# A change to a kernel

A Trainium2 kernel in raw Bass. Each change is traced through the code before it is run; then its result is given, and at the end why.

## The inputs

From the reference program:

~~~python
kernel_name = 'mk_adaln_d1_jaxref_r8_4e1b55'
~~~

The reference program's inputs, by name, type and shape:

~~~text
L0_attn_x: float32 [1, 1024, 512]
L0_attn_wq: float32 [512, 4096]
L0_attn_wk: float32 [512, 1024]
L0_attn_wv: float32 [512, 1024]
L0_attn_wo: float32 [4096, 512]
L0_ffn_W: float32 [512, 512]
L0_ffn_b: float32 [512]
L0_ffn_A: float32 [64, 512]
L0_ffn_B: float32 [512, 64]
L0_ffn_gate_w: float32 [4, 512]
L0_ffn_gate_b: float32 [4]
L0_c: float32 [1, 512]
L0_wmod: float32 [512, 3072]
~~~

## The kernel

This version passes the check below. Parts that the changes do not touch are left out, as marked.

~~~python
from contextlib import ExitStack
import numpy as np
import concourse.bass as bass
from concourse import mybir
from concourse.alu_op_type import AluOpType as ALU
ACT = mybir.ActivationFunctionType
AX_X = mybir.AxisListType.X
F32 = mybir.dt.float32
F32R = mybir.dt.float32r
P = 128
T = 1024
NT = T // P
D = 512
KC = D // P
HEADS, KV_HEADS, HD = 32, 8, 128
GROUPS = KV_HEADS
R = HEADS // KV_HEADS
HALF = 512
# ... lines 19 to 21 left out
RANKS = (8, 16, 32, 64)
NR = len(RANKS)
MAX_R = RANKS[-1]
AG = MAX_R + NR
# ... lines 26 to 39 left out
def causal_mask():
    m = np.zeros((P, T), np.float32)
    m[:, T - P:] = np.where(np.arange(P)[None, :] > np.arange(P)[:, None], MASKED, 0.0)
# ... lines 43 to 61 stand in the diff
    return [range(0, min(i, 3) + 1)] + ([range(4, i + 1)] if i >= 4 else [])
class Numbers:
# ... lines 64 to 70 stand in the diff
            if g:
                self.back(3, g - 1, first=False)
# ... lines 73 to 80 left out
    def step(self, kind, name, g):
        self.count[kind] += 1
        self.of[kind, name, g] = self.count[kind]
    def job(self, job, g):
        what, which, ahead = job
        self.step("a", (what, which), g + ahead)
        if what in "qk":
            self.step("r", (what, which), g + ahead)
    def banks(self, h, i, g):
        for part in range(len(parts(i))):
            self.step("t", (h, i, part), g)
    def front(self, h, g, first):
        before = (h - 1, g) if h else (R - 1, g - 1)
        self.step("s", (h, 0), g)
# ... lines 95 to 137 stand in the diff
        self.job(("pvb", 3, 0), g)
        for t in range(4, NT):
            self.job(("wo", t, 0), g)
    def value(self, kind, name, at, ahead=0):
        if at.turn is None:
            return self.of.get((kind, name, at.g + ahead))
        base = self.of[kind, name, at.g + ahead]
        for turn in range(GROUPS - 1):
            assert self.of[kind, name, at.g + ahead + turn] == base + self.per[kind] * turn
        return base + at.turn * self.per[kind]
    def slot(self, kind, name, at, ahead=0):
        return (self.of[kind, name, at.g + ahead] - 1) % 2
    def last(self, kind, at, *steps):
        def base(step):
            return self.of.get((kind, step[0], at.g + step[1]), -9) - step[2]
        name, ahead, less = max(steps, key=base)
# ... lines 154 to 169 left out
def need(engine, semaphore, value):
    if value is not None:
        engine.wait_ge(semaphore, value)
def need_apart(engine, passed, *waits):
    for semaphore, n in waits:
        need(engine, semaphore, n)
    engine.sem_inc(passed, 1)
def adaln_block(nc, x, wq, wk, wv, wo, ffn_w, ffn_b, ffn_a, ffn_bb, gate_w, gate_b, c, wmod, out):
    N = Numbers()
# ... lines 179 to 181 left out
    with ExitStack() as ctx:
        sb = lambda name, shape, dt=F32: ctx.enter_context(nc.sbuf_tensor(name, shape, dt))
        sem = lambda name: ctx.enter_context(nc.semaphore(name))
# ... lines 185 to 187 left out
        v_hi, v_lo = sb("v_hi", [P, NT, HD], F32R), sb("v_lo", [P, NT, HD], F32R)
# ... lines 189 to 199 left out
        stage = sb("stage", [P, 2, D])
        qc = sb("qc", [P, 2, HALF])
        qr = sb("qr", [P, 2, HALF])
        vt = sb("vt", [P, T])
# ... lines 204 to 212 left out
        S = ctx.enter_context(nc.psum_tensor("scores", [P, 4, HALF], F32))
        TB = ctx.enter_context(nc.psum_tensor("transposed", [P, 2, HALF], F32))
        ACC = ctx.enter_context(nc.psum_tensor("accumulators", [P, 2, HALF], F32))
        S_flat = S[:].rearrange("p b n -> p (b n)")
        c_in, ident_in, tab_in = sem("c_in"), sem("ident_in"), sem("tab_in")
        x_in = [sem(f"x_in{t}") for t in range(NT)]
        mod_in = sem("mod_in")
        stage_in = [sem("stage_in0"), sem("stage_in1")]
        silu_done_exp, silu_done, y_zero = sem("silu_done_exp"), sem("silu_done"), sem("y_zero")
        ln_stat, ln_std, ln_inv, xn_done = sem("ln_stat"), sem("ln_std"), sem("ln_inv"), sem("xn_done")
        xt_full, h_f32, h_hi_done, h_done = sem("xt_full"), sem("h_f32"), sem("h_hi_done"), sem("h_done")
        zeroed = sem("zeroed")
        s_full, s_masked, s_exp, s_inv, s_norm = (sem(n) for n in ("s_full", "s_masked", "s_exp", "s_inv", "s_norm"))
        t_full, t_hi, t_lo = sem("t_full"), sem("t_hi"), sem("t_lo")
        a_full, a_hi, a_swapped, a_taken = sem("a_full"), sem("a_hi"), sem("a_swapped"), sem("a_taken")
        r_sin, r_sum, r_hi, r_lo = sem("r_sin"), sem("r_sum"), sem("r_hi"), sem("r_lo")
        w_hi, w_lo = sem("w_hi"), sem("w_lo")
        vec = sem("vec")
        dve_passed, pool_passed = sem("dve_passed"), sem("pool_passed")
        f_in, f_x = sem("f_in"), [sem(f"x_back{s}") for s in range(4)]
        f_ga, f_x2, f_stat, f_std, f_xn = (sem(n) for n in ("f_ga", "f_x2", "f_stat", "f_std", "f_xn"))
        f_tr, f_aff, f_affv, f_hi, f_lo = (sem(n) for n in ("f_tr", "f_aff", "f_affv", "f_hi", "f_lo"))
        f_gate, f_ffn, f_smax, f_exp, f_tm = (sem(n) for n in ("f_gate", "f_ffn", "f_smax", "f_exp", "f_tm"))
        f_tmt, f_tmhi, f_tmlo, f_full = (sem(n) for n in ("f_tmt", "f_tmhi", "f_tmlo", "f_full"))
        f_sum, f_gb, f_out, stored = (sem(n) for n in ("f_sum", "f_gb", "f_out", "stored"))
        b_in = sem("b_in")
# ... lines 239 to 249 left out
        SCORES_BEFORE = {0: (1, 6), 1: (1, 6), 2: (1, 7), 3: (1, 7), 4: (0, 1), 5: (0, 3), 6: (0, 4), 7: (0, 5)}
# ... lines 251 to 261 left out
        def pt_row(j, half, hi):
            if half == 0:
                i0 = min(j, 2)
                buf, at = (pa_hi if hi else pa_lo), 3 * j + i0
                return i0 * P, buf[:, at:at + 4 - i0, :].rearrange("p a b -> p (a b)")
            buf = pb_hi if hi else pb_lo
            if j < 4:
                return 0, buf[:, 4 * j:4 * j + 4, :].rearrange("p a b -> p (a b)")
            i0 = min(j - 4, 2)
            at = 16 + 3 * (j - 4) + i0
            return i0 * P, buf[:, at:at + 4 - i0, :].rearrange("p a b -> p (a b)")
        def x_tile(t):
            return (qc, qr)[t // 2][:, t % 2, :] if t < 4 else p_large[:, (t - 4) // 2, (t % 2) * D:(t % 2 + 1) * D]
        def f32(ap):
            return ap.bitcast(F32)
# ... lines 277 to 283 stand in the diff
            if what in W_GROUP:
                base = len(W_FIRST) + W_GROUP.index(what) + 1 + W_PER * (at.g + ahead)
# ... lines 286 to 290 left out
        def w_slot(what, at, ahead=0):
            return (w_number(what, Group(at.g), ahead) - 1) % 2
        def stage_count(what, at, ahead=0):
# ... lines 294 to 298 left out
        fw_hi, fw_lo = h_hi[:, :, 0:D], h_lo[:, :, 0:D]
# ... lines 300 to 306 left out
        fb_in = stage[:, 1, 0:KC * MAX_R].rearrange("p (k n) -> p k n", k=KC)
# ... lines 308 to 314 left out
        G7 = Group(GROUPS - 1)
        block = ctx.enter_context(nc.Block())
        @block.sync
        def _(sp):
# ... lines 319 to 328 left out
            def load(what, at, ahead=0):
# ... lines 330 to 335 left out
                else:
                    w, per = weights[kind]
                    src = w.rearrange("(k p) n -> p k n", p=P)[:, :, bass.ds(((at.index + ahead) * per + r) * HD, HD)]
                    dst = stage[:, s, :].rearrange("p (k n) -> p k n", k=KC)
                sp.dma_start(dst, src).then_inc(stage_in[s], 16)
            g0 = Group(0)
# ... lines 342 to 349 stand in the diff
            sp.wait_ge(a_full, N.value("a", ("mod", 1), g0))
            sp.dma_start(mod_w[:, :, 0:D], wmod_v[:, :, 2 * D:3 * D]).then_inc(mod_in, 16)
            sp.dma_start(mod_w[:, :, D:2 * D], wmod_v[:, :, 5 * D:6 * D]).then_inc(mod_in, 16)
            for what in W_GROUP[1:]:
                load(what, g0)
            with sp.Fori(0, GROUPS - 1) as turn:
# ... lines 356 to 358 left out
                for what in W_GROUP:
                    load(what, at)
            sp.wait_ge(r_sum, N.value("r", ("q", (3, 1)), G7))
            sp.wait_ge(a_taken, N.value("a", ("q", (3, 1)), G7))
            sp.dma_start(fw_in, ffn_w.rearrange("(o p) i -> p o i", p=P)).then_inc(f_in, 16)
            sp.wait_ge(w_lo, w_number(("wo", 3), G7))
            sp.dma_start(stage[0:MAX_R, 0, :], ffn_a).then_inc(f_in, 16)
            sp.dma_start(stage[MAX_R:AG, 0, :], gate_w).then_inc(f_in, 16)
            sp.dma_start(fb_in, ffn_bb.rearrange("(k p) r -> p k r", p=P)).then_inc(f_in, 16)
            sp.dma_start(gate_bb[:], gate_b.rearrange("(o r) -> o r", o=1).to_broadcast([P, NR])).then_inc(b_in, 16)
            sp.wait_ge(r_lo, N.value("r", ("q", (3, 1)), G7))
            for t in range(NT):
                if t >= 4:
                    sp.wait_ge(f_x2, t - 3)
                sp.dma_start(x_again(t), x_v[t]).then_inc(f_x[t % 4], 16)
                if t == 3:
                    sp.wait_ge(s_masked, N.value("s", (3, 7), G7))
                    sp.dma_start(ffn_bias, ffn_b.rearrange("(o n) -> o n", o=1).to_broadcast([P, D])).then_inc(b_in, 16)
            for t in range(NT):
                sp.wait_ge(f_out, t + 1)
                sp.dma_start(out[0].rearrange("(t p) d -> t p d", p=P)[t], y[:, t, :]).then_inc(stored, 16)
            sp.wait_ge(stored, 16 * NT)
        @block.tensor
        def _(pe):
            def scores(h, i, at):
                back, tile = SCORES_BEFORE[i]
                hb, ahead = (h, 0) if not back else before(h, at)
# ... lines 386 to 390 left out
                for n in PIECES[i]:
                    for k, (a, b) in enumerate(((q_hi, k_hi), (q_hi, k_lo), (q_lo, k_hi))):
                        mm = nc.tensor.matmul(S_flat[:, c0 + key:c0 + key + n], a[:, i * P:(i + 1) * P],
                                              b[:, key:key + n], start=(k == 0), stop=(k == 2))
                    key += n
                mm.then_inc(s_full, 1)
            def transposes(h, i, at, ahead=0):
                need(pe, s_norm, N.value("s", (h, i), at, ahead))
                for part, js in enumerate(parts(i)):
                    name = (h, i, part)
                    b = N.slot("t", name, at, ahead)
                    need(pe, t_lo, back_of(N.value("t", name, at, ahead), 2))
                    for j in js:
                        mm = nc.tensor.transpose(TB[:, b, (j % 4) * P:(j % 4 + 1) * P], row(i)[:, j * P:(j + 1) * P], ident[:])
                    mm.then_inc(t_full, 1)
            def bank_free(name, at, ahead):
                need(pe, a_taken, back_of(N.value("a", name, at, ahead), 2))
# ... lines 408 to 421 stand in the diff
                head, half = which if kind == "q" else (0, which)
                bank_free(name, at, ahead)
                pe.wait_ge(w_lo, w_number((kind, head), at, ahead))
                w, w_rest = {"q": (wq_hi, wq_lo), "k": (wk_hi, wk_lo), "v": (wv_hi, wv_lo)}[kind]
                acc = ACC[:, N.slot("a", name, at, ahead), :]
                n = 0
                for a, b in ((w, h_hi), (w, h_lo), (w_rest, h_hi)):
                    for k in range(KC):
                        mm = nc.tensor.matmul(acc, a[:, k, :], b[:, k, half * HALF:(half + 1) * HALF],
                                              start=(n == 0), stop=(n == 3 * KC - 1))
                        n += 1
                mm.then_inc(a_full, 1)
            def project_out(t, at, ahead):
# ... lines 435 to 463 left out
            def value_transposes(half, at):
# ... lines 465 to 468 left out
                for j in range(4):
                    c0 = half * HALF + j * P
                    mm = nc.tensor.transpose(TB[:, b, j * P:(j + 1) * P], vt[:, c0:c0 + P], ident[:])
                mm.then_inc(t_full, 1)
            def fill(h, place, at):
                for what, which, ahead in fillers(h, place, at.first):
                    if what == "wo":
                        project_out(which, at, ahead)
                    elif what == "mod":
                        modulation(which, at)
                    else:
                        project((what, which), at, ahead)
            def front(h, at):
                hb, ahead = before(h, at)
# ... lines 483 to 514 stand in the diff
                for k in range(KC):
                    if k == 0:
# ... lines 517 to 519 left out
                    for t in range(4):
                        mm = nc.tensor.transpose(S[:, k, t * P:(t + 1) * P],
                                                 x_tile(4 * half + t)[:, k * P:(k + 1) * P], ident[:])
                    mm.then_inc(xt_full, 1)
# ... lines 524 to 526 left out
            project(("k", 0), g0)
# ... lines 528 to 533 stand in the diff
            front(R - 1, g0)
            with pe.Fori(0, GROUPS - 1) as turn:
                at = Group(1, turn)
                back(R - 1, Group(0, turn))
                for h in range(R - 1):
                    front(h, at)
                    back(h, at)
                front(R - 1, at)
            def tail_bank(name):
# ... lines 543 to 554 stand in the diff
            mm.then_inc(t_full, 1)
            bank = tail_bank(("B", 0))
            for o in range(KC):
                mm = nc.tensor.transpose(bank[0:MAX_R, o * P:(o + 1) * P], fb_in[:, o, :], ident[:])
            mm.then_inc(t_full, 1)
            transposes(3, 4, G7)
# ... lines 561 to 574 stand in the diff
                if t == 0:
# ... lines 576 to 579 left out
                for k in range(KC):
                    mm = nc.tensor.transpose(S[:, 2 + s, k * P:(k + 1) * P], xn2(s)[:, k * P:(k + 1) * P], ident[:])
                mm.then_inc(f_tr, 1)
            def feed(t):
# ... lines 584 to 598 left out
                for a, b in ((h2_hi(s), fw_hi), (h2_hi(s), fw_lo), (h2_lo(s), fw_hi)):
                    for k in range(KC):
                        mm = nc.tensor.matmul(S[:, s, :], a[:, k, :], b[:, k, :], start=(n == 0), stop=False)
                        n += 1
                mm.then_inc(f_ffn, 1)
            def low_rank(t):
                s = t % 2
                pe.wait_ge(f_tm, t + 1)
                nc.tensor.transpose(TB[0:MAX_R, s, 2 * P:3 * P], tm(s), ident[:]).then_inc(f_tmt, 1)
                pe.wait_ge(f_tmlo, t + 1)
                for n, (a, b) in enumerate(((tm_hi(s), fb_hi), (tm_hi(s), fb_lo), (tm_lo(s), fb_hi))):
# ... lines 610 to 617 stand in the diff
                    low_rank(t - 1)
                if t < NT:
                    feed(t)
        @block.scalar
        def _(act):
            def exp(h, i, at):
                need(act, s_masked, N.value("s", (h, i), at))
                nc.scalar.activation(row(i), row(i), ACT.Exp, bias=negmax[:, i:i + 1], scale=-1.0,
                                     accum_out=rowsum[:, i:i + 1]).then_inc(s_exp, 1)
            def transposed_hi(h, i, at, ahead=0):
                for part, js in enumerate(parts(i)):
                    name = (h, i, part)
                    need(act, t_full, N.value("t", name, at, ahead))
                    src = TB[:, N.slot("t", name, at, ahead), 0:len(js) * P].rearrange("p (a b) -> p a b", b=P)
                    nc.scalar.activation(pt_of(i, part, True), src, ACT.Copy).then_inc(t_hi, 1)
# ... lines 633 to 642 left out
            def swap_halves(name, at, ahead=0):
                need(act, a_full, N.value("a", name, at, ahead))
                need(act, r_sum, back_of(N.value("r", name, at, ahead), 2))
                acc = ACC[:, N.slot("a", name, at, ahead), :]
                dst = qr[:, N.slot("r", name, at, ahead), :]
                nc.scalar.activation(dst[0:HD // 2, :], acc[HD // 2:HD, :], ACT.Copy)
                nc.scalar.activation(dst[HD // 2:HD, :], acc[0:HD // 2, :], ACT.Copy).then_inc(a_swapped, 1)
            def rotated_hi(name, at, ahead=0):
                kind, which = name
                need(act, r_sum, N.value("r", name, at, ahead))
                if kind == "k" and which == 0:
                    need(act, s_full, N.value("s", (R - 1, 7), at, ahead - 1))
                dst, half = (q_hi, which[1]) if kind == "q" else (k_hi, which)
                nc.scalar.activation(dst[:, half * HALF:(half + 1) * HALF], qc[:, N.slot("r", name, at, ahead), :],
                                     ACT.Copy).then_inc(r_hi, 1)
            def split_hi(what, at, ahead=0):
# ... lines 659 to 665 left out
                need(act, a_full, N.value("a", last_use[0], at, last_use[1]))
# ... lines 667 to 674 stand in the diff
                hb, ahead = before(h, at)
                exp(h, 0, at)
                exp(h, 1, at)
# ... lines 678 to 682 left out
                if h or not at.first:
                    rotated_hi(("q", (h, 1)), at)
                if h == 0:
# ... lines 686 to 726 stand in the diff
                nc.scalar.activation(rstd[:, 4 * half:4 * half + 4], rstd[:, 4 * half:4 * half + 4],
# ... lines 728 to 743 stand in the diff
            front(R - 1, g0)
            with act.Fori(0, GROUPS - 1) as turn:
                at = Group(1, turn)
                back(R - 1, Group(0, turn))
                for h in range(R - 1):
                    front(h, at)
                    back(h, at)
                front(R - 1, at)
# ... lines 752 to 759 stand in the diff
            transposed_hi(3, 4, G7)
            exp(3, 6, G7)
# ... lines 762 to 793 left out
        def _(dve):
# ... lines 795 to 810 left out
            def inverse(h, i, at):
                need(dve, s_exp, N.value("s", (h, i), at))
                nc.vector.reciprocal(rowinv[:, i:i + 1], rowsum[:, i:i + 1]).then_inc(s_inv, 1)
            def transposed_lo(h, i, at, ahead=0):
                for part, js in enumerate(parts(i)):
                    name = (h, i, part)
                    need(dve, t_hi, N.value("t", name, at, ahead))
                    src = TB[:, N.slot("t", name, at, ahead), 0:len(js) * P].rearrange("p (a b) -> p a b", b=P)
                    nc.vector.tensor_tensor(pt_of(i, part, False), src, f32(pt_of(i, part, True)),
                                            ALU.subtract).then_inc(t_lo, 1)
# ... lines 821 to 826 left out
            def output_lo(h, half, at, ahead=0):
# ... lines 828 to 832 left out
                nc.vector.tensor_tensor(o_lo[:, h, cols], ACC[:, N.slot("a", name, at, ahead), :],
                                        f32(o_hi[:, h, cols]), ALU.subtract).then_inc(a_taken, 1)
            def times_cos(name, at, ahead=0):
                kind, which = name
# ... lines 837 to 839 left out
                nc.vector.tensor_tensor(qc[:, N.slot("r", name, at, ahead), :], ACC[:, N.slot("a", name, at, ahead), :],
                                        trig[:, 0, half * HALF:(half + 1) * HALF], ALU.mult).then_inc(a_taken, 1)
            def rotated_lo(name, at, ahead=0):
                kind, which = name
                half = which[1] if kind == "q" else which
                cols = slice(half * HALF, (half + 1) * HALF)
                hi, lo = (q_hi, q_lo) if kind == "q" else (k_hi, k_lo)
# ... lines 847 to 857 stand in the diff
                dve.wait_ge(y_zero, 1)
                need(dve, a_taken, back_of(N.value("a", name, at, ahead), 2))
                nc.vector.tensor_tensor(y[:, t, :], ACC[:, N.slot("a", name, at, ahead), :], y[:, t, :],
                                        ALU.add).then_inc(a_taken, 1)
            def split_lo(what, at, ahead=0):
                kind, r = what
                s = w_slot(what, at, ahead)
                dve.wait_ge(w_hi, w_number(what, at, ahead))
                hi, lo = {"q": (wq_hi, wq_lo), "k": (wk_hi, wk_lo), "v": (wv_hi, wv_lo), "wo": (wo_hi, wo_lo)}[kind]
                if kind == "wo":
                    hi, lo = hi[:, r, :], lo[:, r, :]
                else:
                    hi, lo = hi[:].rearrange("p k n -> p (k n)"), lo[:].rearrange("p k n -> p (k n)")
                nc.vector.tensor_tensor(lo, stage[:, s, :], f32(hi), ALU.subtract).then_inc(w_lo, 1)
            def take_modulation(m, at):
                name = ("mod", m)
                dve.wait_ge(a_full, N.value("a", name, at))
                acc = ACC[:, N.slot("a", name, at), :]
                if m < 2:
                    nc.vector.tensor_copy(modc[:, 2 * m, :], acc[:, 0:KC])
                    link(nc.vector.tensor_scalar(modc[:, 2 * m + 1, :], acc[:, KC:2 * KC], 1.0, None, ALU.add))
                    nc.vector.engine_nop().then_inc(a_taken, 1)
                else:
                    gate = (ga_b, gb_b)[m - 2]
                    link(nc.vector.tensor_scalar(gate[:], acc, 0.0, 2.0, ALU.is_ge, ALU.mult))
                    link(nc.vector.scalar_tensor_tensor(out=acc, in0=gate[:], scalar=-1.0, in1=acc, op0=ALU.add,
                                                        op1=ALU.mult))
# ... lines 885 to 896 stand in the diff
                        if which == 2:
                            dve.wait_ge(t_full, N.value("t", ("v", 1), at))
# ... lines 899 to 903 left out
                        take_modulation(which, at)
            def front(h, at):
# ... lines 906 to 966 stand in the diff
                    link(nc.vector.bn_stats(stats[:, t, :], x_tile(t)))
# ... lines 968 to 999 left out
            dve.wait_ge(tab_in, 32)
# ... lines 1001 to 1010 stand in the diff
            front(R - 1, g0)
            with dve.Fori(0, GROUPS - 1) as turn:
                at = Group(1, turn)
                back(R - 1, Group(0, turn))
                for h in range(R - 1):
                    front(h, at)
                    back(h, at)
                front(R - 1, at)
# ... lines 1019 to 1040 stand in the diff
            output_lo(3, 1, G7)
            def second_norm(t):
                s = t % 2
                dve.wait_ge(f_x2, t + 1)
                link(nc.vector.bn_stats(stats[:, t, :], y[:, t, :]))
                link(nc.vector.bn_aggr(mv[:, t, :], stats[:, t, :]))
# ... lines 1047 to 1051 left out
                else:
                    dve.wait_ge(t_full, N.value("t", (3, 3, 0), G7))
# ... lines 1054 to 1089 left out
            def low_rank_lo(t):
                s = t % 2
                dve.wait_ge(f_tmhi, t + 1)
                nc.vector.tensor_tensor(tm_lo(s), TB[0:MAX_R, s, 2 * P:3 * P], f32(tm_hi(s)), ALU.subtract).then_inc(f_tmlo, 1)
            def result(t):
                s = t % 2
                dve.wait_ge(f_full, t + 1)
                nc.vector.tensor_tensor(f_tmp(s), S[:, s, :], ffn_bias, ALU.add).then_inc(f_sum, 1)
                dve.wait_ge(f_sum, t + 1)
                link(nc.vector.tensor_tensor(f_tmp(s), f_tmp(s), gb_b[:], ALU.mult))
                nc.vector.tensor_tensor(y[:, t, :], y[:, t, :], f_tmp(s), ALU.add).then_inc(f_out, 1)
            for t in range(NT + 1):
                if t + 4 < NT:
                    add_output(t + 4, G7, 0)
                if t < NT:
                    second_norm(t)
                    second_h(t)
                if t >= 1:
                    low_rank_lo(t - 1)
                if t < NT:
# ... lines 1110 to 1113 left out
        def _(pool):
            def normalise(h, i, at):
                need_apart(pool, pool_passed, (s_inv, N.value("s", (h, i), at)))
                nc.gpsimd.tensor_scalar(row(i), row(i), rowinv[:, i:i + 1], 1.0, ALU.mult, ALU.mult).then_inc(s_norm, 1)
            def rotate(name, at, ahead=0):
                kind, which = name
# ... lines 1120 to 1126 left out
                need(pool, a_taken, N.value("a", name, at, ahead))
                nc.gpsimd.tensor_tensor(qc[:, s, :], qc[:, s, :], qr[:, s, :], ALU.add).then_inc(r_sum, 1)
# ... lines 1129 to 1147 stand in the diff
            g0 = Group(0)
# ... lines 1149 to 1152 left out
            for h in range(R - 1):
                front(h, g0)
                if h == 1:
                    pool.wait_ge(a_full, N.value("a", ("mod", 3), g0))
# ... lines 1157 to 1159 left out
            with pool.Fori(0, GROUPS - 1) as turn:
                at = Group(1, turn)
                back(R - 1, Group(0, turn))
                for h in range(R - 1):
# ... lines 1164 to 1171 stand in the diff
                pool.wait_ge(f_ga, t + 1)
                pool.wait_ge(f_x[t % 4], 16 * (t // 4 + 1))
# ... lines 1174 to 1196 left out
~~~

## The check

Each version is built for the chip and then run in the instruction-level simulator with its race detector on. The run must end, and the outputs must be finite and agree with the reference within bounds. A version can fail by a data race, a semaphore race, a deadlock, NaN or inf, wrong values, a read of memory that it has not written, or a refusal by the build. The simulator fills memory that was never written with NaN and refuses most reads of bytes that still belong to an earlier tile. The race detector takes semaphore waits and drains, with what follows from them, as order. Queue order serves between TensorE's matmuls and transposes, except in the row-tile case below; on another engine it does not order a compute instruction's write after an earlier compute instruction's read, whatever the distance. It also counts as data races, when nothing orders them, two engines on one PSUM bank and 32-partition quadrant, reads included; two matmuls from different row tiles of one tiling mode into one bank and quadrant; and two Pool instructions in which different Q7 cores both read or both write the same 16 partitions, the cores being counted from each operand's start partition. A wait on an engine's compute instruction covers its earlier compute instructions. Most reads of SBUF or PSUM bytes last written under another tensor's name are refused, padding included.

## Change 1, to the kernel above

~~~diff
--- before.py
+++ after.py
@@ -43,19 +43,20 @@
     return m
 def fillers(h, place, first):
     wo = lambda *tiles: [] if first else [("wo", t, -1) for t in tiles]
+    mod = lambda *which: [("mod", m, 0) for m in which] if first else []
     jobs = {
-        (0, 1): [("k", 1, 0), ("v", 0, 0), ("v", 1, 0)],
-        (0, 2): [("mod", 1, 0)] if first else wo(0, 1),
-        (0, 3): wo(2, 3) + [("q", (1, 0), 0)],
-        (0, 4): [("mod", 2, 0), ("mod", 3, 0)] if first else wo(4, 5),
-        (0, 5): [("q", (1, 1), 0)] + wo(6),
+        (0, 1): [("k", 1, 0)],
+        (0, 2): wo(0) + mod(1),
+        (0, 3): wo(1),
+        (0, 4): wo(2, 3) + [("q", (1, 0), 0)],
+        (0, 5): wo(4, 5, 6) + mod(2, 3) + [("q", (1, 1), 0)],
         (1, 1): wo(7),
-        (1, 3): [("q", (2, 0), 0)],
+        (1, 4): [("q", (2, 0), 0)],
         (1, 5): [("q", (2, 1), 0)],
-        (2, 3): [("q", (3, 0), 0)],
+        (2, 4): [("q", (3, 0), 0)],
         (2, 5): [("q", (3, 1), 0)],
-        (3, 4): [("q", (0, 0), 1), ("k", 0, 1)],
-        (3, 5): [("q", (0, 1), 1)],
+        (3, 4): [("q", (0, 0), 1)],
+        (3, 5): [("k", 0, 1), ("q", (0, 1), 1), ("v", 0, 1), ("v", 1, 1)],
     }
     return jobs.get((h, place), [])
 def parts(i):
@@ -64,7 +65,7 @@
     def __init__(self):
         self.count = dict.fromkeys("star", 0)
         self.of = {}
-        for job in (("mod", 0, 0), ("k", 0, 0), ("q", (0, 0), 0), ("q", (0, 1), 0)):
+        for job in (("mod", 0, 0), ("k", 0, 0), ("q", (0, 0), 0), ("q", (0, 1), 0), ("v", 0, 0), ("v", 1, 0)):
             self.job(job, 0)
         marks = []
         for g in range(GROUPS):
@@ -95,43 +96,58 @@
         self.step("s", (h, 1), g)
         for job in fillers(h, 1, first):
             self.job(job, g)
+        self.step("s", (h, 2), g)
         if before[1] >= 0:
             self.banks(before[0], 7, before[1])
-        self.step("s", (h, 2), g)
         self.step("s", (h, 3), g)
         if before[1] >= 0:
             self.job(("pvb", before[0], 0), before[1])
         if h == 0:
             self.step("t", ("v", 0), g)
             self.step("t", ("v", 1), g)
+    def back(self, h, g, first, jobs=fillers):
+        self.step("s", (h, 4), g)
+        for job in jobs(h, 2, first):
+            self.job(job, g)
         self.banks(h, 0, g)
         self.banks(h, 1, g)
-        self.step("s", (h, 4), g)
-        for job in fillers(h, 2, first):
+        self.step("s", (h, 5), g)
+        for job in jobs(h, 3, first):
             self.job(job, g)
         self.banks(h, 2, g)
         self.banks(h, 3, g)
-        self.step("s", (h, 5), g)
-    def back(self, h, g, first, jobs=fillers):
-        for job in jobs(h, 3, first):
+        for job in jobs(h, 4, first):
             self.job(job, g)
         self.banks(h, 4, g)
         self.step("s", (h, 6), g)
         self.job(("pva", h, 0), g)
         self.banks(h, 5, g)
-        for job in jobs(h, 4, first):
-            self.job(job, g)
         self.step("s", (h, 7), g)
-        self.banks(h, 6, g)
         for job in jobs(h, 5, first):
             self.job(job, g)
+        self.banks(h, 6, g)
     def tail(self):
         g = GROUPS - 1
-        for k in range(KC):
+        self.step("s", (3, 4), g)
+        for k in (0, 1):
             self.step("t", ("W", k), g)
+        self.banks(3, 0, g)
+        self.banks(3, 1, g)
+        self.step("s", (3, 5), g)
+        for k in (2, 3):
+            self.step("t", ("W", k), g)
+        self.banks(3, 2, g)
+        self.banks(3, 3, g)
         self.step("t", ("A", 0), g)
         self.step("t", ("B", 0), g)
-        self.back(3, g, first=False, jobs=lambda h, place, first: [("wo", {4: 0, 5: 1}[place], 0)] if place > 3 else [])
+        self.banks(3, 4, g)
+        self.step("s", (3, 6), g)
+        self.job(("pva", 3, 0), g)
+        self.banks(3, 5, g)
+        self.step("s", (3, 7), g)
+        self.job(("wo", 0, 0), g)
+        self.job(("wo", 1, 0), g)
+        self.banks(3, 6, g)
         self.job(("wo", 2, 0), g)
         self.job(("wo", 3, 0), g)
         self.banks(3, 7, g)
@@ -277,7 +293,7 @@
         def before(h, at):
             return (h - 1, 0) if h else (R - 1, -1)
         W_FIRST = [("k", 0), ("q", 0), ("v", 0)]
-        W_GROUP = [("q", 1), ("q", 2), ("q", 3), ("wo", 0), ("wo", 1), ("wo", 2), ("wo", 3)]
+        W_GROUP = [("q", 1), ("q", 2), ("wo", 0), ("q", 3), ("wo", 1), ("wo", 2), ("wo", 3)]
         W_NEXT = [("q", 0), ("k", 0), ("v", 0)]
         W_PER = len(W_GROUP) + len(W_NEXT)
         def w_number(what, at, ahead=0):
@@ -342,8 +358,8 @@
             load(("k", 0), g0)
             load(("q", 0), g0)
             sp.dma_start(trig[:], trig_c).then_inc(tab_in, 16)
+            load(("v", 0), g0)
             sp.dma_start(mask[:], mask_c).then_inc(tab_in, 16)
-            load(("v", 0), g0)
             sp.wait_ge(a_full, N.value("a", ("mod", 0), g0))
             sp.dma_start(mod_w, wmod_v[:, :, 3 * D:5 * D]).then_inc(mod_in, 16)
             load(("q", 1), g0)
@@ -408,14 +424,20 @@
             def weighted(h, half, at, ahead=0):
                 name = (("pva", "pvb")[half], h)
                 bank_free(name, at, ahead)
-                last = (h, 3, 0) if half == 0 else (h, 7, 1)
-                need(pe, t_lo, N.value("t", last, at, ahead))
                 acc = ACC[:, N.slot("a", name, at, ahead), :]
-                for k, (v, hi) in enumerate(((v_hi, True), (v_hi, False), (v_lo, True))):
-                    for j in range(4 * (half + 1)):
-                        c0, pt = pt_row(j, half, hi)
-                        mm = nc.tensor.matmul(acc[:, c0:HALF], v[:, j, :], pt, start=(k == 0 and j == 0),
-                                              stop=(k == 2 and j == 4 * half + 3))
+                hi_lo = [(v_hi, True), (v_lo, True), (v_hi, False)]
+                if half == 0:
+                    steps = [(t_lo, (h, 3, 0), hi_lo, range(4))]
+                else:
+                    steps = [(t_hi, (h, 7, 0), hi_lo[:2], range(4)), (t_lo, (h, 7, 0), hi_lo[2:], range(4)),
+                             (t_lo, (h, 7, 1), hi_lo, range(4, 8))]
+                for done, tiles, products, keys in steps:
+                    need(pe, done, N.value("t", tiles, at, ahead))
+                    for v, hi in products:
+                        for j in keys:
+                            c0, pt = pt_row(j, half, hi)
+                            mm = nc.tensor.matmul(acc[:, c0:HALF], v[:, j, :], pt, start=(hi and v is v_hi and j == 0),
+                                                  stop=(not hi and j == 4 * half + 3))
                 mm.then_inc(a_full, 1)
             def project(name, at, ahead=0):
                 kind, which = name
@@ -483,32 +505,32 @@
                 scores(h, 0, at)
                 scores(h, 1, at)
                 fill(h, 1, at)
+                scores(h, 2, at)
                 if h or not at.first:
                     transposes(hb, 7, at, ahead)
-                scores(h, 2, at)
                 scores(h, 3, at)
                 if h or not at.first:
                     weighted(hb, 1, at, ahead)
                 if h == 0:
                     value_transposes(0, at)
                     value_transposes(1, at)
+            def back(h, at):
+                scores(h, 4, at)
+                fill(h, 2, at)
                 transposes(h, 0, at)
                 transposes(h, 1, at)
-                scores(h, 4, at)
-                fill(h, 2, at)
+                scores(h, 5, at)
+                fill(h, 3, at)
                 transposes(h, 2, at)
                 transposes(h, 3, at)
-                scores(h, 5, at)
-            def back(h, at):
-                fill(h, 3, at)
+                fill(h, 4, at)
                 transposes(h, 4, at)
                 scores(h, 6, at)
                 weighted(h, 0, at)
                 transposes(h, 5, at)
-                fill(h, 4, at)
                 scores(h, 7, at)
+                fill(h, 5, at)
                 transposes(h, 6, at)
-                fill(h, 5, at)
             g0 = Group(0)
             pe.wait_ge(ident_in, 16)
             for half in range(2):
@@ -528,6 +550,8 @@
             project(("q", (0, 0)), g0)
             pe.wait_ge(h_done, 2 * KC)
             project(("q", (0, 1)), g0)
+            project(("v", 0), g0)
+            project(("v", 1), g0)
             for h in range(R - 1):
                 front(h, g0)
                 back(h, g0)
@@ -543,12 +567,23 @@
                 b = N.slot("t", name, G7)
                 pe.wait_ge(t_lo, N.value("t", name, G7) - 2)
                 return TB[:, b, :]
-            pe.wait_ge(f_in, 16 * 4)
-            for k in range(KC):
+            def weight_transposes(k):
                 bank = tail_bank(("W", k))
                 for o in range(KC):
                     mm = nc.tensor.transpose(bank[:, o * P:(o + 1) * P], fw_in[:, o, k * P:(k + 1) * P], ident[:])
                 mm.then_inc(t_full, 1)
+            scores(3, 4, G7)
+            pe.wait_ge(f_in, 16)
+            weight_transposes(0)
+            weight_transposes(1)
+            transposes(3, 0, G7)
+            transposes(3, 1, G7)
+            scores(3, 5, G7)
+            weight_transposes(2)
+            weight_transposes(3)
+            transposes(3, 2, G7)
+            transposes(3, 3, G7)
+            pe.wait_ge(f_in, 16 * 4)
             bank = tail_bank(("A", 0))
             for k in range(KC):
                 mm = nc.tensor.transpose(bank[:, k * AG:(k + 1) * AG], ag_in[:, k * P:(k + 1) * P], ident[0:AG, 0:AG])
@@ -561,14 +596,16 @@
             scores(3, 6, G7)
             weighted(3, 0, G7)
             transposes(3, 5, G7)
+            scores(3, 7, G7)
             project_out(0, G7, 0)
-            scores(3, 7, G7)
+            project_out(1, G7, 0)
             transposes(3, 6, G7)
-            project_out(1, G7, 0)
             project_out(2, G7, 0)
             project_out(3, G7, 0)
             transposes(3, 7, G7)
             weighted(3, 1, G7)
+            for t in range(NT // 2, NT):
+                project_out(t, G7, 0)
             def spread(t):
                 s = t % 2
                 pe.wait_ge(f_xn, t + 1)
@@ -610,8 +647,6 @@
                     mm = nc.tensor.matmul(S[:, s, :], a, b, start=False, stop=(n == 2))
                 mm.then_inc(f_full, 1)
             for t in range(NT + 1):
-                if 4 <= t + 4 < NT:
-                    project_out(t + 4, G7, 0)
                 if t < NT:
                     spread(t)
                 if t >= 1:
@@ -667,8 +702,8 @@
                 dst = {"q": wq_hi, "k": wk_hi, "v": wv_hi}.get(kind)
                 dst = wo_hi[:, r, :] if kind == "wo" else dst[:].rearrange("p k n -> p (k n)")
                 nc.scalar.activation(dst, stage[:, s, :], ACT.Copy).then_inc(w_hi, 1)
-            def fill(h, place, at):
-                for what, which, ahead in fillers(h, place, at.first):
+            def fill(h, place, at, jobs=slice(None)):
+                for what, which, ahead in fillers(h, place, at.first)[jobs]:
                     if what in "qk":
                         swap_halves((what, which), at, ahead)
             def front(h, at):
@@ -686,41 +721,45 @@
                     rotated_hi(("k", 1), at)
                 if h < R - 1:
                     split_hi(("q", h + 1), at)
+                else:
+                    split_hi(("wo", 3), at)
                 if h or not at.first:
                     output_hi(hb, 1, at, ahead)
                 if h == 0:
                     value_hi(0, at)
                     value_hi(1, at)
+            def back(h, at):
+                last = h == R - 1
                 transposed_hi(h, 0, at)
                 transposed_hi(h, 1, at)
+                if last:
+                    split_hi(("q", 0), at, 1)
                 exp(h, 4, at)
                 transposed_hi(h, 2, at)
                 transposed_hi(h, 3, at)
                 exp(h, 5, at)
+                if h == 1:
+                    split_hi(("wo", 0), at)
                 if h == 2:
-                    split_hi(("wo", 0), at)
                     split_hi(("wo", 1), at)
-                    split_hi(("wo", 2), at)
-                    split_hi(("wo", 3), at)
-            def back(h, at):
-                last = h == R - 1
+                fill(h, 4, at)
+                transposed_hi(h, 4, at)
                 if last:
-                    for what in W_NEXT:
-                        split_hi(what, at, 1)
-                fill(h, 3, at)
-                transposed_hi(h, 4, at)
+                    split_hi(("k", 0), at, 1)
                 exp(h, 6, at)
-                if not last:
-                    rotated_hi(("q", (h + 1, 0)), at)
                 output_hi(h, 0, at)
                 transposed_hi(h, 5, at)
-                fill(h, 4, at)
+                rotated_hi(("q", ((h + 1) % R, 0)), at, int(last))
                 exp(h, 7, at)
+                if h == 2:
+                    split_hi(("wo", 2), at)
+                if last:
+                    split_hi(("v", 0), at, 1)
+                fill(h, 5, at, slice(0, -1))
+                if last:
+                    rotated_hi(("k", 0), at, 1)
                 transposed_hi(h, 6, at)
-                if last:
-                    rotated_hi(("q", (0, 0)), at, 1)
-                    rotated_hi(("k", 0), at, 1)
-                fill(h, 5, at)
+                fill(h, 5, at, slice(-1, None))
             g0 = Group(0)
             for half in range(2):
                 act.wait_ge(ln_stat, half + 1)
@@ -728,16 +767,20 @@
                                      ACT.Sqrt).then_inc(ln_std, 1)
             act.wait_ge(c_in, 16)
             nc.scalar.activation(silu[:, 1, :], silu[:, 0, :], ACT.Exp, scale=-1.0).then_inc(silu_done_exp, 1)
-            for what in W_FIRST:
+            for what in W_FIRST[:2]:
                 split_hi(what, g0)
             for n in range(2 * KC):
                 act.wait_ge(h_f32, n + 1)
                 half, k = divmod(n, KC)
                 nc.scalar.activation(h_hi[:, k, half * HALF:(half + 1) * HALF], vt[:, (n % 2) * HALF:(n % 2 + 1) * HALF],
                                      ACT.Copy).then_inc(h_hi_done, 1)
-            for job in (("k", 0), ("q", (0, 0)), ("q", (0, 1))):
-                swap_halves(job, g0)
-                rotated_hi(job, g0)
+            swap_halves(("k", 0), g0)
+            swap_halves(("q", (0, 0)), g0)
+            rotated_hi(("k", 0), g0)
+            split_hi(W_FIRST[2], g0)
+            rotated_hi(("q", (0, 0)), g0)
+            swap_halves(("q", (0, 1)), g0)
+            rotated_hi(("q", (0, 1)), g0)
             for h in range(R - 1):
                 front(h, g0)
                 back(h, g0)
@@ -752,8 +795,16 @@
             def weight_hi(name, dst, rows=P):
                 act.wait_ge(t_full, N.value("t", name, G7))
                 nc.scalar.activation(dst, TB[0:rows, N.slot("t", name, G7), :], ACT.Copy).then_inc(t_hi, 1)
-            for k in range(KC):
-                weight_hi(("W", k), fw_hi[:, k, :])
+            weight_hi(("W", 0), fw_hi[:, 0, :])
+            weight_hi(("W", 1), fw_hi[:, 1, :])
+            transposed_hi(3, 0, G7)
+            transposed_hi(3, 1, G7)
+            exp(3, 4, G7)
+            weight_hi(("W", 2), fw_hi[:, 2, :])
+            weight_hi(("W", 3), fw_hi[:, 3, :])
+            transposed_hi(3, 2, G7)
+            transposed_hi(3, 3, G7)
+            exp(3, 5, G7)
             act.wait_ge(t_full, N.value("t", ("A", 0), G7))
             nc.scalar.activation(vt[:, 0:KC * AG], TB[:, N.slot("t", ("A", 0), G7), 0:KC * AG], ACT.Copy).then_inc(t_hi, 1)
             weight_hi(("B", 0), fb_hi, MAX_R)
@@ -847,11 +898,12 @@
                 need(dve, r_hi, N.value("r", name, at, ahead))
                 nc.vector.tensor_tensor(lo[:, cols], qc[:, N.slot("r", name, at, ahead), :], f32(hi[:, cols]),
                                         ALU.subtract).then_inc(r_lo, 1)
-            def copy_values(half, at):
+            def copy_values(half, at, ahead=0):
                 name = ("v", half)
-                need(dve, a_full, N.value("a", name, at))
-                need(dve, t_full, N.value("t", name, at, -1))
-                nc.vector.tensor_copy(vt[:, half * HALF:(half + 1) * HALF], ACC[:, N.slot("a", name, at), :]).then_inc(a_taken, 1)
+                need(dve, a_full, N.value("a", name, at, ahead))
+                need(dve, t_full, N.value("t", name, at, ahead - 1))
+                nc.vector.tensor_copy(vt[:, half * HALF:(half + 1) * HALF],
+                                      ACC[:, N.slot("a", name, at, ahead), :]).then_inc(a_taken, 1)
             def add_output(t, at, ahead):
                 name = ("wo", t)
                 need(dve, a_full, N.value("a", name, at, ahead))
@@ -885,12 +937,13 @@
                     link(nc.vector.tensor_scalar(acc, acc, 0.25, None, ALU.max))
                     nc.vector.scalar_tensor_tensor(out=gate[:], in0=gate[:], scalar=-1.0, in1=acc, op0=ALU.add,
                                                    op1=ALU.mult).then_inc(a_taken, 1)
-            def fill(h, place, at):
-                for what, which, ahead in fillers(h, place, at.first):
+            def fill(h, place, at, jobs=slice(None), back=0):
+                for what, which, ahead in fillers(h, place, at.g == back)[jobs]:
+                    ahead -= back
                     if what in "qk":
                         times_cos((what, which), at, ahead)
                     elif what == "v":
-                        copy_values(which, at)
+                        copy_values(which, at, ahead)
                     elif what == "wo":
                         add_output(which, at, ahead)
                     else:
@@ -906,61 +959,68 @@
                 hb, ahead = before(h, at)
                 masked(h, 0, at)
                 masked(h, 1, at)
+                if h or not at.first:
+                    fill(hb, 5, at, slice(-1, None), -ahead)
                 inverse(h, 0, at)
+                inverse(h, 1, at)
                 fill(h, 1, at)
-                inverse(h, 1, at)
+                masked(h, 2, at)
                 if h or not at.first:
                     transposed_lo(hb, 7, at, ahead)
-                masked(h, 2, at)
                 masked(h, 3, at)
                 inverse(h, 2, at)
+                inverse(h, 3, at)
                 if h or not at.first:
                     rotated_lo(("q", (h, 1)), at)
                 if h == 0:
                     rotated_lo(("k", 1), at)
-                inverse(h, 3, at)
                 if h < R - 1:
                     split_lo(("q", h + 1), at)
+                else:
+                    split_lo(("wo", 3), at)
                 if h or not at.first:
                     output_lo(hb, 1, at, ahead)
                 if h == 0:
                     value_lo(0, at)
                     value_lo(1, at)
+            def back(h, at):
+                last = h == R - 1
+                masked(h, 4, at)
+                fill(h, 2, at)
                 transposed_lo(h, 0, at)
                 transposed_lo(h, 1, at)
-                masked(h, 4, at)
-                fill(h, 2, at)
+                if last:
+                    split_lo(("q", 0), at, 1)
+                masked(h, 5, at)
                 inverse(h, 4, at)
+                fill(h, 3, at)
                 transposed_lo(h, 2, at)
                 transposed_lo(h, 3, at)
-                masked(h, 5, at)
+                inverse(h, 5, at)
+                if h == 1:
+                    split_lo(("wo", 0), at)
                 if h == 2:
-                    inverse(h, 5, at)
-                    for r in range(R):
-                        split_lo(("wo", r), at)
-            def back(h, at):
-                last = h == R - 1
-                if last:
-                    for what in W_NEXT:
-                        split_lo(what, at, 1)
-                fill(h, 3, at)
-                if h != 2:
-                    inverse(h, 5, at)
+                    split_lo(("wo", 1), at)
+                fill(h, 4, at, slice(0, -1))
                 transposed_lo(h, 4, at)
                 masked(h, 6, at)
-                if not last:
-                    rotated_lo(("q", (h + 1, 0)), at)
+                fill(h, 4, at, slice(-1, None))
+                if last:
+                    split_lo(("k", 0), at, 1)
                 inverse(h, 6, at)
                 output_lo(h, 0, at)
                 transposed_lo(h, 5, at)
-                fill(h, 4, at)
                 masked(h, 7, at)
+                rotated_lo(("q", ((h + 1) % R, 0)), at, int(last))
+                inverse(h, 7, at)
+                if h == 2:
+                    split_lo(("wo", 2), at)
+                if last:
+                    split_lo(("v", 0), at, 1)
+                fill(h, 5, at, slice(0, -1))
+                if last:
+                    rotated_lo(("k", 0), at, 1)
                 transposed_lo(h, 6, at)
-                inverse(h, 7, at)
-                if last:
-                    rotated_lo(("q", (0, 0)), at, 1)
-                    rotated_lo(("k", 0), at, 1)
-                fill(h, 5, at)
             for half in range(2):
                 for t in range(4 * half, 4 * half + 4):
                     dve.wait_ge(x_in[t], 16)
@@ -1001,10 +1061,12 @@
             times_cos(("k", 0), g0)
             times_cos(("q", (0, 0)), g0)
             rotated_lo(("k", 0), g0)
+            split_lo(W_FIRST[2], g0)
             rotated_lo(("q", (0, 0)), g0)
             times_cos(("q", (0, 1)), g0)
             rotated_lo(("q", (0, 1)), g0)
-            split_lo(W_FIRST[2], g0)
+            copy_values(0, g0)
+            copy_values(1, g0)
             for h in range(R - 1):
                 front(h, g0)
                 back(h, g0)
@@ -1019,22 +1081,31 @@
             def weight_lo(name, hi, lo, rows=P):
                 dve.wait_ge(t_hi, N.value("t", name, G7))
                 nc.vector.tensor_tensor(lo, TB[0:rows, N.slot("t", name, G7), :], f32(hi), ALU.subtract).then_inc(t_lo, 1)
-            for k in range(KC):
-                weight_lo(("W", k), fw_hi[:, k, :], fw_lo[:, k, :])
+            masked(3, 4, G7)
+            weight_lo(("W", 0), fw_hi[:, 0, :], fw_lo[:, 0, :])
+            weight_lo(("W", 1), fw_hi[:, 1, :], fw_lo[:, 1, :])
+            transposed_lo(3, 0, G7)
+            transposed_lo(3, 1, G7)
+            masked(3, 5, G7)
+            inverse(3, 4, G7)
+            weight_lo(("W", 2), fw_hi[:, 2, :], fw_lo[:, 2, :])
+            weight_lo(("W", 3), fw_hi[:, 3, :], fw_lo[:, 3, :])
+            transposed_lo(3, 2, G7)
+            transposed_lo(3, 3, G7)
+            inverse(3, 5, G7)
             dve.wait_ge(t_hi, N.value("t", ("A", 0), G7))
             nc.vector.engine_nop().then_inc(t_lo, 1)
             weight_lo(("B", 0), fb_hi, fb_lo, MAX_R)
-            inverse(3, 5, G7)
             transposed_lo(3, 4, G7)
             masked(3, 6, G7)
             inverse(3, 6, G7)
             output_lo(3, 0, G7)
             transposed_lo(3, 5, G7)
+            masked(3, 7, G7)
             add_output(0, G7, 0)
-            masked(3, 7, G7)
-            transposed_lo(3, 6, G7)
             inverse(3, 7, G7)
             add_output(1, G7, 0)
+            transposed_lo(3, 6, G7)
             add_output(2, G7, 0)
             add_output(3, G7, 0)
             transposed_lo(3, 7, G7)
@@ -1129,19 +1200,21 @@
             def front(h, at):
                 if h or not at.first:
                     rotate(("q", (h, 1)), at)
+                normalise(h, 0, at)
+                normalise(h, 1, at)
                 if h == 0:
                     rotate(("k", 1), at)
-                for i in range(6):
-                    normalise(h, i, at)
+                normalise(h, 2, at)
+                normalise(h, 3, at)
             def back(h, at):
-                if h < R - 1:
-                    rotate(("q", (h + 1, 0)), at)
-                    normalise(h, 6, at)
-                else:
-                    normalise(h, 6, at)
-                    rotate(("q", (0, 0)), at, 1)
+                last = h == R - 1
+                normalise(h, 4, at)
+                normalise(h, 5, at)
+                rotate(("q", ((h + 1) % R, 0)), at, int(last))
+                normalise(h, 6, at)
+                normalise(h, 7, at)
+                if last:
                     rotate(("k", 0), at, 1)
-                normalise(h, 7, at)
             for buf, tile in ((pa_hi, 11), (pa_lo, 11), (pb_hi, 27), (pb_lo, 27)):
                 ins = nc.gpsimd.memset(f32(buf[:, tile, :]), 0.0)
             ins.then_inc(zeroed, 1)
@@ -1164,8 +1237,8 @@
                     front(h, at)
                     back(h, at)
                 front(R - 1, at)
-            normalise(3, 6, G7)
-            normalise(3, 7, G7)
+            for i in range(4, 8):
+                normalise(3, i, G7)
             for t in range(NT):
                 pool.wait_ge(a_taken, N.value("a", ("wo", t), G7))
                 nc.gpsimd.tensor_tensor(y[:, t, :], y[:, t, :], ga_b[:], ALU.mult).then_inc(f_ga, 1)
~~~

### Trace

1. The diff, hunk by hunk.
 - `fillers`, `Numbers`: jobs move between places. v projections become (3,5) jobs one group ahead. `t` and `a` numbers follow.
 - `W_GROUP`: wo0 comes before q3. Touches `stage` slots and `w_hi`/`w_lo` numbers.
 - sync: v load before the mask DMA (`stage_in`, `tab_in`).
 - `weighted`: three product/key steps with `t_hi`/`t_lo` waits, ACC bank.
 - PE `front`/`back`, prologue and tail: new order over S, TB, ACC. `project_out` 4 to 7 leaves the last loop and stands before it.
 - ACT and DVE `front`/`back`/`fill`, prologue, tail: matching order, sliced jobs. `copy_values` gains `ahead`.
 - Pool: normalise and rotate reordered.

2. Prologue. `Numbers` gives a: mod0=1, k0=2, q00=3, q01=4, v0=5, v1=6. PE projects k0, q00, q01, v0, v1. DVE takes k0, q00, q01, then `copy_values(0, g0)`, `copy_values(1, g0)`. v0 needs a_taken 3 (q00) and w_lo 3, and `split_lo(W_FIRST[2], g0)` stands before `times_cos(("q", (0, 1)), g0)`. Is `vt` overwritten while its staging reads are open? PE passed `pe.wait_ge(h_done, 2 * KC)` before the v projections and DVE waits on their a_full, so the wait chain closes it.

3. Mask after v. The v load reuses slot 0 and needs w_lo 1. DVE's `wait_ge(tab_in, 32)` now depends on SP passing that load. The DVE call splitting k is in lines left out. `times_cos(("k", 0), g0)` follows the tab wait and the old order has no printed k split after it, while k's projection needs w_lo 1. The split therefore stands before the wait, and no cycle forms.

4. Weights order. ACT splits q1 (front 0), q2 (front 1), wo0 (back 1), q3 (front 2), wo1 and wo2 (back 2), wo3 (front 3), then q0, k0, v0 (back 3). DVE has the same order, and it equals `W_GROUP` plus `W_NEXT`. wo0 is overwritten in back 1, after wo7 of the previous group at place (1,1). Closed.

5. `weighted`, half 1. Keys 0 to 3 with hi probabilities wait for t_hi of (h,7,0). Is `v_lo` complete, since DVE writes it? The same head's half 0 already waited for t_lo of (h,3,0), numbered above ("v",1). Start is true once: `hi and v is v_hi and j == 0`. Stop is true once, at the last matmul, (v_hi, False, j=7). Column 0 starts at j=0, so the whole bank row is set first. Half 0 ends at j=3 of the same product. The group is sound.

6. Steady group, a order near heads 3 and 0: q00', pva3, k0', q01', v0', v1', k1, pvb3. DVE takes k0', q01', v0' by `slice(0, -1)`, then v1' in the next front by `slice(-1, None)`, with `ahead -= back` giving 1-1=0, then k1, then pvb3. For head 0 the deferred list is (3,5), which does not depend on `first`. A group has 28 a jobs (k1, 8 wo, 6 q, 5 ahead, 8 pv), 50 t steps and 10 r steps, all even, so slots stay fixed across turns.

7. Overwrite of `o_hi` by head 0. pva0 covers tokens 0 to 511; wo 0 to 3 stand in places 2, 3 and 4, before `weighted(h, 0, at)`. pvb0 covers the rest; wo 4 to 6 stand in (0,5) and wo7 in (1,1), before pvb0. The a_full wait orders them.

8. k half 0 is rewritten by `rotated_hi(("k", 0), at, 1)` in back 3, which waits for s_full of (3,7). PE issues `scores(h, 7, at)` before `fill(h, 5, at)`. Pool rotates k0 after normalise 7, and inverse 7 precedes the k0 `times_cos`. No cycle.

9. Tail, first part. Numbers: (3,4), W0, W1, banks 0 and 1, (3,5), W2, W3, banks 2 and 3, A, B, bank 4, and so on. PE, ACT and DVE agree. DVE `masked(3, 4, G7)` precedes W0. wo0 and wo1 precede bank 6 on PE; DVE does add 0, inverse 7, add 1, transposed_lo 6. wo2 needs a_taken of wo0. Closed.

10. Tail, end. `Numbers.tail` gives consecutive a numbers: call wo3 = n, pvb3 = n+1, wo4 = n+2, wo5 = n+3, wo6 = n+4, wo7 = n+5. PE now runs
 `for t in range(NT // 2, NT): project_out(t, G7, 0)`
 in full before the loop with `spread(t)`. ACC has two banks, and `bank_free` waits for `back_of(N.value("a", name, at, ahead), 2)` on a_taken. Thus, for its bank, wo4 needs n (wo3 taken), wo5 needs n+1 (pvb3 taken by `output_lo(3, 1, G7)`), wo6 needs n+2 (wo4 taken), and wo7 needs n+3 (wo5 taken). The body of `project_out` is left out; every other ACC producer printed calls `bank_free`.

11. Does DVE take wo5 without PE's later work? Its last loop is untouched: at t=0, `add_output(4, G7, 0)`, `second_norm(0)`, `second_h(0)`; only at t=1 does `add_output(5, G7, 0)` follow. So a_taken reaches n+2 at t=0, which frees wo6 but not wo7. DVE then enters `second_h(0)`.

12. What does `second_h(0)` need? Its body is left out. PE's `spread(0)` transposes `xn2(0)` into `S[:, 2 + s, ...]` and increments f_tr, and `feed` uses `h2_hi(s)` and `h2_lo(s)`, which are the transposed, modulated and split forms. DVE's part of making h2 therefore needs f_tr 1 directly or through ACT. `spread(0)` now stands behind `project_out(7)` on PE's queue.

13. The cycle: PE at wo7 waits for a_taken n+3. That increment is DVE's `add_output(5)`, behind `second_h(0)`. That call needs f_tr 1, which is `spread(0)`, behind wo7. Before the change PE issued `project_out(t + 4)` in turn t just ahead of `spread(t)`, matching DVE's loop, so wo7 came at t=3. No other printed line raises a_taken at this point; Pool only waits on it.

14. Weighing. Steps 2 to 9 found sound numbering and order. Step 13 is a cycle on every schedule, resting on two inferences about unprinted bodies: that `project_out` frees its bank, and that `second_h` uses the transposed tile. Were the bank wait absent, wo7 would race DVE's read of wo5, but the pattern of the kernel favours the wait. The forecast is a hang in the tail, with PE held at `project_out(7)`.

Verdict before the run: it deadlocks (chance of passing: 5 in 100).

### Result

The version failed with a semaphore race.

~~~text
SemaphoreRace: PE (I-2151) waits for semaphore $147 f_in >= 16, which can be met by SP (I-185) (incremented it to 16) and also by SP (I-189) (incremented it to 64): on hardware the wait may pass after either.
~~~

## Trying a fix

The message says that PE's `pe.wait_ge(f_in, 16)` can be met by SP's increment to 16 and also by a later SP increment that brings `f_in` to 64. SP posts four DMAs on this semaphore: `fw_in`, then `ffn_a`, `gate_w` and `fb_in` after a wait on `w_lo`. Nothing holds the last three until PE has passed its wait, and the completions of these four DMAs have no order among themselves, so 16 does not name `fw_in`. The change added this partial wait; the old tail waited for 64. Waiting for all four before `weight_transposes(0)` fixes the meaning and leaves any unprinted use of `f_in` valid, which moving a DMA to another semaphore might not. Step 13's cycle is a second fault: PE's early `project_out(7)` needs `add_output(5)`, queued on DVE behind `second_h(0)`. These four jobs must again alternate with `spread`.

~~~diff
--- before.py
+++ after.py
@@ -574,5 +574,5 @@
                 mm.then_inc(t_full, 1)
             scores(3, 4, G7)
-            pe.wait_ge(f_in, 16)
+            pe.wait_ge(f_in, 16 * 4)
             weight_transposes(0)
             weight_transposes(1)
@@ -584,5 +584,4 @@
             transposes(3, 2, G7)
             transposes(3, 3, G7)
-            pe.wait_ge(f_in, 16 * 4)
             bank = tail_bank(("A", 0))
             for k in range(KC):
@@ -605,6 +604,4 @@
             transposes(3, 7, G7)
             weighted(3, 1, G7)
-            for t in range(NT // 2, NT):
-                project_out(t, G7, 0)
             def spread(t):
                 s = t % 2
@@ -648,4 +645,6 @@
                 mm.then_inc(f_full, 1)
             for t in range(NT + 1):
+                if 4 <= t + 4 < NT:
+                    project_out(t + 4, G7, 0)
                 if t < NT:
                     spread(t)
~~~

The full count of 64 needs every one of the four DMAs. SP's `w_lo` wait is met by `split_lo(("wo", 3), at)` in DVE's last front, which needs nothing from PE's tail, so the earlier full wait closes no cycle. `project_out(t + 4)` again matches DVE's `add_output(t + 4)`, and the `a` numbers stay in the same order. The remaining risk is a fault in the reordered tail or in unprinted waits that the first message hid. Chance of passing: 77 in 100.

The patched version passed the check.

The run confirms that the `f_in` race is gone; the patched version was not run on a chip. The wait for 64 cures it with more order than needed: of the four loads `weight_transposes(0)` to `(3)` read only `fw_in`, and they give up their start ahead of the other loads. A semaphore of its own for `fw_in` would keep it.

That the cycle "is a second fault" rests on left-out bodies, and no run tested that hunk alone. "These four jobs must again alternate with `spread`" is false: DVE's `add_output` for tiles 4 to 7 could instead move ahead of its last loop. The patch gives up the early `project_out` 4 to 7.

## Why change 1 failed

A wait for part of a DMA semaphore's total is sound only if the later increments are ordered after the wait, or after the increments that it counts. The wait on `w_lo` gives neither order. Before the change the full sum protected these lines.

The fault matters on a chip too. The Trainium skill's DMA page says that DMAs in flight on one semaphore can fill each other's counts. On HWDGE, unused engines' increments are posted at once. `gate_w` covers AG - MAX_R = 4 partitions, so k is at most 4 and at least 12 of its 16 come without data. PE could transpose a `fw_in` that has not landed.

The trace in hindsight. Step 9 went wrong. It compared the order of W, A, B and bank numbers, wrote "Closed", and never visited the added `pe.wait_ge(f_in, 16)`; step 1 did not list `f_in` either. No step asked whether the partial wait can be met only by the first DMA. The four printed `.then_inc(f_in, 16)` show 16 to be an intermediate value.

Step 14 therefore called steps 2 to 9 sound, which does not hold for step 9, and made the hang its forecast. The failing run reported the race instead, so no run shows the cycle of steps 10 to 13. It stays likely, resting on the left-out bodies of `project_out` and `second_h`. The patched version does not have it: `project_out(t + 4)` stands again just ahead of `spread(t)`.

To carry over. When a change waits for part of a DMA semaphore's total, list every DMA that increments it and check that the later ones are ordered after the wait or after the increments that it counts; otherwise wait for the full total, or give the part that is waited for its own semaphore.
